# A small Pool memset ahead of each expert-result scatter, on a spare slice of the `v_blocks` buffer

A Trainium2 kernel in raw Bass, reviewed for correctness before it was run.

## The reference

~~~python
import numpy as np
import jax
import jax.numpy as jnp
def _softmax(x, axis=-1):
    return jax.nn.softmax(x, axis=axis)
def _gelu(x):
    return jax.nn.gelu(x, approximate=True)
def _silu(x):
    return jax.nn.silu(x)
def _sigmoid(x):
    return jax.nn.sigmoid(x)
def _layernorm(x, axis=-1, eps=1e-05):
    m = jnp.mean(x, axis=axis, keepdims=True)
    v = jnp.var(x, axis=axis, keepdims=True)
    return (x - m) / jnp.sqrt(v + eps)
def _scatter_add(tgt, idx, src, axis=0):
    return tgt.at[idx].add(src)
def _segment_sum(src, seg, n):
    return jax.ops.segment_sum(src, seg, n)
kernel_name = 'mk_decoder_postln_d1_seqx_r8_6158b8'
def setup_inputs(seed: int=0):
    np.random.seed(seed)
    _w = jnp.asarray
    def _rec_inputs():
        import jax
        import jax.numpy as jnp
        _rk = jax.random.key(seed)
        x = -0.0002928 + 1 * jax.random.normal(jax.random.fold_in(_rk, 1), (32, 64, 128), jnp.float32)
        _lenS = 64 - jax.random.randint(jax.random.fold_in(_rk, 7), (32,), 0, max(1, 64 // 4) + 1, jnp.int32)
        _lenS2 = 64 - jax.random.randint(jax.random.fold_in(_rk, 8), (32,), 0, max(1, 64 // 4) + 1, jnp.int32)
        _ctx_1024P = jax.random.normal(jax.random.fold_in(_rk, 11), (32, 16, 128), jnp.float32)
        _ctx_1024c = jax.random.dirichlet(jax.random.fold_in(_rk, 511), 0.3 * jnp.ones((16,), jnp.float32), (32, 64))
        _ctx_1024t = jnp.einsum('bsk,bkd->bsd', _ctx_1024c, _ctx_1024P)
        _ctx_1024t = _ctx_1024t * jax.lax.rsqrt(jnp.mean(jnp.square(_ctx_1024t)) + 1e-12) * 0.953939
        ctx_1024 = -1.39393e-06 + 0.999914 * (_ctx_1024t + 0.3 * jax.random.normal(jax.random.fold_in(_rk, 611), (32, 64, 128), jnp.float32))
        return (x, ctx_1024)
    x, ctx_1024 = _rec_inputs()
    def _L0_attn_setup():
        import jax, jax.numpy as jnp
        import numpy as np
        NUM_HEADS = 16
        CHUNK_SIZE = 64
        NEG_INF = -1000000000.0
        def chunk_mask(seq_len, chunk_size):
            idx = jnp.arange(seq_len)
            cid = idx // chunk_size
            future = idx[None, :] > idx[:, None]
            diff_chunk = cid[None, :] != cid[:, None]
            return future & diff_chunk
        key = jax.random.key(seed)
        k1, k2, k3 = jax.random.split(key, 3)
        S, B, E = (256, 2, 128)
        x = jax.random.normal(k1, (S, B, E), dtype=jnp.float32)
        in_proj_w = jax.random.normal(k2, (3 * E, E), dtype=jnp.float32) * E ** (-0.5)
        in_proj_b = jnp.zeros((3 * E,), dtype=jnp.float32)
        out_proj_w = jax.random.normal(k3, (E, E), dtype=jnp.float32) * E ** (-0.5)
        out_proj_b = jnp.zeros((E,), dtype=jnp.float32)
        return {'x': x, 'in_proj_w': in_proj_w, 'in_proj_b': in_proj_b, 'out_proj_w': out_proj_w, 'out_proj_b': out_proj_b}
    _L0_attn_all = _L0_attn_setup()
    _L0_attn_in = {k: v for k, v in _L0_attn_all.items() if k in ('in_proj_w', 'in_proj_b', 'out_proj_w', 'out_proj_b')}
    del _L0_attn_all
    def _L0_xattn_setup():
        import jax, jax.numpy as jnp
        import numpy as np
        N, T, HID, H = (2, 256, 128, 16)
        D = HID // H
        key = jax.random.key(seed)
        ks = jax.random.split(key, 11)
        s = 1.0 / np.sqrt(HID)
        return {'q': jax.random.normal(ks[0], (N, T, HID), jnp.float32), 'k': jax.random.normal(ks[1], (N, T, HID), jnp.float32), 'v': jax.random.normal(ks[2], (N, T, HID), jnp.float32), 'Wq': jax.random.normal(ks[3], (HID, HID), jnp.float32) * s, 'bq': jnp.zeros((HID,), jnp.float32), 'Wk': jax.random.normal(ks[4], (HID, HID), jnp.float32) * s, 'bk': jnp.zeros((HID,), jnp.float32), 'Wv': jax.random.normal(ks[5], (HID, HID), jnp.float32) * s, 'bv': jnp.zeros((HID,), jnp.float32), 'Wo': jax.random.normal(ks[6], (HID, HID), jnp.float32) * s, 'bo': jnp.zeros((HID,), jnp.float32)}
    _L0_xattn_all = _L0_xattn_setup()
    _L0_xattn_in = {k: v for k, v in _L0_xattn_all.items() if k in ('Wq', 'bq', 'Wk', 'bk', 'Wv', 'bv', 'Wo', 'bo')}
    del _L0_xattn_all
    def _L0_ffn_setup():
        import jax, jax.numpy as jnp
        import numpy as np
        D_MODEL = 128
        D_FF = 512
        NUM_M = 2
        E_ROUTER = 8 * NUM_M - 1
        D_FF_R = D_FF // NUM_M
        TOP_K = NUM_M * 2 - 1
        B, T = (2, 256)
        def _expert_stack(x, W1, b1, W2, b2):
            h = jax.nn.gelu(jnp.einsum('btd,edf->ebtf', x, W1) + b1[:, None, None, :], approximate=False)
            return jnp.einsum('ebtf,efd->ebtd', h, W2) + b2[:, None, None, :]
        key = jax.random.key(seed)
        ks = jax.random.split(key, 12)
        s = lambda fan_in: 1.0 / np.sqrt(fan_in)
        x = jax.random.normal(ks[0], (B, T, D_MODEL), dtype=jnp.float32)
        sW1 = jax.random.uniform(ks[1], (1, D_MODEL, D_FF), jnp.float32, -s(D_MODEL), s(D_MODEL))
        sb1 = jax.random.uniform(ks[2], (1, D_FF), jnp.float32, -s(D_MODEL), s(D_MODEL))
        sW2 = jax.random.uniform(ks[3], (1, D_FF, D_MODEL), jnp.float32, -s(D_FF), s(D_FF))
        sb2 = jax.random.uniform(ks[4], (1, D_MODEL), jnp.float32, -s(D_FF), s(D_FF))
        rW1 = jax.random.uniform(ks[5], (E_ROUTER, D_MODEL, D_FF_R), jnp.float32, -s(D_MODEL), s(D_MODEL))
        rb1 = jax.random.uniform(ks[6], (E_ROUTER, D_FF_R), jnp.float32, -s(D_MODEL), s(D_MODEL))
        rW2 = jax.random.uniform(ks[7], (E_ROUTER, D_FF_R, D_MODEL), jnp.float32, -s(D_FF_R), s(D_FF_R))
        rb2 = jax.random.uniform(ks[8], (E_ROUTER, D_MODEL), jnp.float32, -s(D_FF_R), s(D_FF_R))
        gW = jax.random.uniform(ks[9], (D_MODEL, E_ROUTER), jnp.float32, -s(D_MODEL), s(D_MODEL))
        gb = jax.random.uniform(ks[10], (E_ROUTER,), jnp.float32, -s(D_MODEL), s(D_MODEL))
        return {'x': x, 'sW1': sW1, 'sb1': sb1, 'sW2': sW2, 'sb2': sb2, 'rW1': rW1, 'rb1': rb1, 'rW2': rW2, 'rb2': rb2, 'gW': gW, 'gb': gb}
    _L0_ffn_all = _L0_ffn_setup()
    _L0_ffn_in = {k: v for k, v in _L0_ffn_all.items() if k in ('sW1', 'sb1', 'sW2', 'sb2', 'rW1', 'rb1', 'rW2', 'rb2', 'gW', 'gb')}
    del _L0_ffn_all
    return {'x': x, 'ctx_1024': ctx_1024, 'L0_attn_in_proj_w': _L0_attn_in['in_proj_w'], 'L0_attn_in_proj_b': _L0_attn_in['in_proj_b'], 'L0_attn_out_proj_w': _L0_attn_in['out_proj_w'], 'L0_attn_out_proj_b': _L0_attn_in['out_proj_b'], 'L0_xattn_Wq': _L0_xattn_in['Wq'], 'L0_xattn_bq': _L0_xattn_in['bq'], 'L0_xattn_Wk': _L0_xattn_in['Wk'], 'L0_xattn_bk': _L0_xattn_in['bk'], 'L0_xattn_Wv': _L0_xattn_in['Wv'], 'L0_xattn_bv': _L0_xattn_in['bv'], 'L0_xattn_Wo': _L0_xattn_in['Wo'], 'L0_xattn_bo': _L0_xattn_in['bo'], 'L0_ffn_sW1': _L0_ffn_in['sW1'], 'L0_ffn_sb1': _L0_ffn_in['sb1'], 'L0_ffn_sW2': _L0_ffn_in['sW2'], 'L0_ffn_sb2': _L0_ffn_in['sb2'], 'L0_ffn_rW1': _L0_ffn_in['rW1'], 'L0_ffn_rb1': _L0_ffn_in['rb1'], 'L0_ffn_rW2': _L0_ffn_in['rW2'], 'L0_ffn_rb2': _L0_ffn_in['rb2'], 'L0_ffn_gW': _L0_ffn_in['gW'], 'L0_ffn_gb': _L0_ffn_in['gb']}
def reference(x, ctx_1024, L0_attn_in_proj_w, L0_attn_in_proj_b, L0_attn_out_proj_w, L0_attn_out_proj_b, L0_xattn_Wq, L0_xattn_bq, L0_xattn_Wk, L0_xattn_bk, L0_xattn_Wv, L0_xattn_bv, L0_xattn_Wo, L0_xattn_bo, L0_ffn_sW1, L0_ffn_sb1, L0_ffn_sW2, L0_ffn_sb2, L0_ffn_rW1, L0_ffn_rb1, L0_ffn_rW2, L0_ffn_rb2, L0_ffn_gW, L0_ffn_gb):
    import jax
    import jax.numpy as jnp
    def _L0_attn_ref(x, in_proj_w, in_proj_b, out_proj_w, out_proj_b):
        import jax, jax.numpy as jnp
        import numpy as np
        NUM_HEADS = 16
        CHUNK_SIZE = 64
        NEG_INF = -1000000000.0
        def chunk_mask(seq_len, chunk_size):
            idx = jnp.arange(seq_len)
            cid = idx // chunk_size
            future = idx[None, :] > idx[:, None]
            diff_chunk = cid[None, :] != cid[:, None]
            return future & diff_chunk
        S, B, E = x.shape
        H = NUM_HEADS
        D = E // H
        qkv = x @ in_proj_w.T + in_proj_b
        q, k, v = jnp.split(qkv, 3, axis=-1)
        q = q.reshape(S, B, H, D)
        k = k.reshape(S, B, H, D)
        v = v.reshape(S, B, H, D)
        scale = 1.0 / jnp.sqrt(jnp.asarray(D, dtype=x.dtype))
        scores = jnp.einsum('sbhd,tbhd->bhst', q * scale, k)
        mask = chunk_mask(S, CHUNK_SIZE)
        scores = jnp.where(mask[None, None, :, :], NEG_INF, scores)
        attn = jax.nn.softmax(scores, axis=-1)
        out = jnp.einsum('bhst,tbhd->sbhd', attn, v).reshape(S, B, E)
        return out @ out_proj_w.T + out_proj_b
    def _L0_xattn_ref(q, k, v, Wq, bq, Wk, bk, Wv, bv, Wo, bo):
        import jax, jax.numpy as jnp
        import numpy as np
        N, T, HID, H = (2, 256, 128, 16)
        D = HID // H
        n, t, _ = q.shape
        qh = (q @ Wq + bq).reshape(n, H, t, D)
        kh = (k @ Wk + bk).reshape(n, H, t, D)
        vh = (v @ Wv + bv).reshape(n, H, t, D)
        scores = jnp.einsum('nhtd,nhsd->nhts', qh, kh) / jnp.sqrt(jnp.float32(HID))
        attn = jax.nn.softmax(scores, axis=1)
        out = jnp.einsum('nhts,nhsd->nhtd', attn, vh).reshape(n, t, H * D)
        return out @ Wo + bo
    def _L0_ffn_ref(x, sW1, sb1, sW2, sb2, rW1, rb1, rW2, rb2, gW, gb):
        import jax, jax.numpy as jnp
        import numpy as np
        D_MODEL = 128
        D_FF = 512
        NUM_M = 2
        E_ROUTER = 8 * NUM_M - 1
        D_FF_R = D_FF // NUM_M
        TOP_K = NUM_M * 2 - 1
        B, T = (2, 256)
        def _expert_stack(x, W1, b1, W2, b2):
            h = jax.nn.gelu(jnp.einsum('btd,edf->ebtf', x, W1) + b1[:, None, None, :], approximate=False)
            return jnp.einsum('ebtf,efd->ebtd', h, W2) + b2[:, None, None, :]
        shared_enc = _expert_stack(x, sW1, sb1, sW2, sb2).sum(0)
        weights = jax.nn.softmax(x @ gW + gb, axis=-1)
        topv, topi = jax.lax.top_k(weights, TOP_K)
        gated = (jax.nn.one_hot(topi, E_ROUTER, dtype=weights.dtype) * topv[..., None]).sum(axis=-2)
        router_out = _expert_stack(x, rW1, rb1, rW2, rb2)
        router_enc = jnp.einsum('ebtd,bte->btd', router_out, gated)
        return shared_enc + router_enc + x
    x = _layernorm(x + _L0_attn_ref(x, L0_attn_in_proj_w, L0_attn_in_proj_b, L0_attn_out_proj_w, L0_attn_out_proj_b), axis=-1)
    x = _layernorm(x + _L0_xattn_ref(x, ctx_1024, ctx_1024, L0_xattn_Wq, L0_xattn_bq, L0_xattn_Wk, L0_xattn_bk, L0_xattn_Wv, L0_xattn_bv, L0_xattn_Wo, L0_xattn_bo), axis=-1)
    x = _layernorm(x + _L0_ffn_ref(x, L0_ffn_sW1, L0_ffn_sb1, L0_ffn_sW2, L0_ffn_sb2, L0_ffn_rW1, L0_ffn_rb1, L0_ffn_rW2, L0_ffn_rb2, L0_ffn_gW, L0_ffn_gb), axis=-1)
    return x
_drawn_inputs = setup_inputs
def setup_inputs(seed=0):
    import zlib
    import numpy as np
    out = dict(_drawn_inputs(seed))
    spreads = {'L0_attn_in_proj_b': (0.0, 0.1),
     'L0_attn_out_proj_b': (0.0, 0.1),
     'L0_xattn_bq': (0.0, 0.712),
     'L0_xattn_bk': (0.0, 0.605),
     'L0_xattn_bv': (0.0, 0.1),
     'L0_xattn_bo': (0.0, 0.1)}
    factors = {'L0_ffn_sb1': 6.415,
     'L0_ffn_sb2': 4.365,
     'L0_ffn_rW1': 2.716,
     'L0_ffn_rb1': 8.0,
     'L0_ffn_rb2': 8.0,
     'L0_ffn_gW': 2.772,
     'L0_ffn_gb': 8.0}
    for name, (base, spread) in spreads.items():
        noise = np.random.default_rng([zlib.crc32(name.encode()), seed]).standard_normal(out[name].shape)
        drawn = base * np.exp(spread * noise) if base else spread * noise
        out[name] = jnp.asarray(drawn.astype(out[name].dtype))
    for name, factor in factors.items():
        out[name] = (out[name] * factor).astype(out[name].dtype)
    return out
~~~

## The kernel before

This version passed the check below.

Parts that the change does not touch are left out, as marked.

~~~python
from contextlib import ExitStack
import concourse.bass as bass
from concourse import mybir
F32 = mybir.dt.float32
I32 = mybir.dt.int32
BF16 = mybir.dt.bfloat16
ALU = mybir.AluOpType
ACT = mybir.ActivationFunctionType
AX_X = mybir.AxisListType.X
P = 128
E = 128
S, B = 32, 64
T = S * B
NG = T // P
NC = 4
D = 8
NP = NG
OCT = 4
PAIRS = 4
EPS = 1e-5
W_Q, W_K, W_V, W_O, X_Q, X_K, X_V, X_O = (i * E for i in range(8))
C_ID = 0
C_HG = 128
C_H4 = 132
C_N2 = 136
C_PAR = 138
C_TRI = 140
C_POS = C_TRI + P
C_BIAS = C_POS + 1
C_END = C_BIAS + 3
R_BO, R_XQ, R_XK, R_XO, R_XV = (i * E for i in range(5))
R_END = 6 * E
NE = 15
FE = 256
NX = NE + 2
TOPK = 3
EW = FE + 2 * E + 2
ROOM = T + P
NT = (TOPK * T + NE * (P - 1)) // P
TABLE = NT + -NT % 4
NL = NC + 2
RUNS = NL * NE
DONE_BY = tuple((4 * P * TOPK * (c + 1) + NE * (P - 1)) // P for c in range(NC))
SOON = (NC - 1) * 4 * TOPK
NB = 8
NS = 5
XW = E + 2
ROWS = NE * ROOM + P
K_IOTA, K_BASE, K_T, K_TP, K_J = 0, NE, 2 * NE, 2 * NE + TABLE, 2 * NE + 2 * TABLE
K_L = K_J + T // P
K_FIRST = K_L + NE * NE
K_RUN = K_FIRST + NE
K_END = K_RUN + RUNS + 1
def build(nc, x_t, x_n, ctx_k, ctx_v, w_pack, c_pack, b_row, e_w, e_b2, g_w, g_b, k_row, dst_rows, out):
    v_scr = nc.dram_tensor("v_scr", [T, E], F32).ap()
    x1_scr = nc.dram_tensor("x1_scr", [T, E], F32).ap()
    x_srt = nc.dram_tensor("x_srt", [ROWS, XW], F32).ap()
    y_tok = nc.dram_tensor("y_tok", [NT * P + TOPK * T, E], F32).ap()
    with ExitStack() as ctx:
        def sb(name, shape, dt=F32):
            return ctx.enter_context(nc.sbuf_tensor(name, shape, dt))
        def sem(name):
            return ctx.enter_context(nc.semaphore(name))
        psum = ctx.enter_context(nc.psum_tensor("psum", [P, 8 * 512], F32))
        bank = [psum[:, 512 * i:512 * i + 512] for i in range(8)]
        weights = sb("weights", [P, 8 * E])
        consts = sb("consts", [P, C_END])
        bias_rows = sb("bias_rows", [P, R_END])
        neg_id = sb("neg_id", [P, P], BF16)
        bias_k_masked = sb("bias_k_masked", [P, 4])
        bias_q_masked = sb("bias_q_masked", [P, 4])
        minus_half = sb("minus_half", [P, 4])
        xT = sb("xT", [P, T])
        x_rows = sb("x_rows", [P, NG, E])
        ctxT_k = sb("ctxT_k", [P, OCT, 4, P])
        ctxT_v = sb("ctxT_v", [P, OCT, 4, P])
        v_rows = sb("v_rows", [P, NG, E])
        v_blocks = sb("v_blocks", [P, B, E])
        q_heads = sb("q_heads", [P, 2, 16, 128])
        k_heads = sb("k_heads", [P, 2, 4, 512])
        maxes = sb("maxes", [P, 2, 16], BF16)
        probs = sb("probs", [P, 3, 512])
        prob_sums = sb("prob_sums", [P, 2, 16])
        inv_sums = sb("inv_sums", [P, 2, 16])
        turned_room = sb("turned_room", [P, 2048])
        x1_pre = sb("x1_pre", [P, 2, 4, E])
        bn1 = sb("bn1", [P, 2, 4, 6])
        mean_var1 = sb("mean_var1", [P, 2, 4, 2])
        rstd1 = sb("rstd1", [P, 2, 4])
        k_heads2 = sb("k_heads2", [P, 2, OCT, 512])
        v_pairs = sb("v_pairs", [P, NP, 8, 2, 16])
        maxes2 = sb("maxes2", [P, 2, B], BF16)
        prob_sums2 = sb("prob_sums2", [P, 2, B])
        inv_sums2 = sb("inv_sums2", [P, 2, B])
        bn2 = sb("bn2", [P, 2, 4, 6])
        mean_var2 = sb("mean_var2", [P, 2, 4, 3])
        rstd2 = sb("rstd2", [P, 2, 4])
        nmean2 = sb("nmean2", [P, 2, 4])
        expert_w = sb("expert_w", [P, NX, EW])
        router_w = sb("router_w", [P, NE])
        router_b = sb("router_b", [P, NE])
        row_consts = sb("row_consts", [P, K_END])
        result_rows = sb("result_rows", [P, NG * TOPK + TABLE], I32)
        tri = sb("tri", [P, P], BF16)
        ones = sb("ones", [P, P], BF16)
        pad = sb("pad", [P, XW])
        route_in = sb("route_in", [P, 4, NE + 8])
        route_exp = sb("route_exp", [P, 4, NE + TOPK])
        chosen = sb("chosen", [P, NG, NE], BF16)
        chosen_sum = sb("chosen_sum", [P, NE])
        carry = sb("carry", [P, NC + 1, NE], BF16)
        y_rows = sb("y_rows", [P, TABLE], I32)
        slot = sb("slot", [P, NG * TOPK], mybir.dt.uint32)
        ends = sb("ends", [P, NE], I32)
        totals = sb("totals", [P, NL, NE])
        more_sum = sb("more_sum", [P, NL + 1, NE])
        run_end = sb("run_end", [P, NL, NE])
        run_over = sb("run_over", [P, RUNS + 2])
        run_data = sb("run_data", [P, 2, RUNS + 1])
        tile_data = sb("tile_data", [P, 32])
        t_data = sb("t_data", [P, 32], I32)
        used_f = sb("used_f", [1, TABLE])
        done_count = sb("done_count", [1, 2])
        t_late = sb("t_late", [1, NB], I32)
        t_landed = sb("t_landed", [1, 2, NB], I32)
        logit_sum = sb("logit_sum", [P, NG])
        top_experts = sb("top_experts", [P, 4, 8], mybir.dt.uint32)
        x1 = x_rows
        probs_turned = turned_room[:, 0:1024].rearrange("p (a b) -> p a b", a=2)
        head_out = turned_room[:, 1024:1024 + 2 * P].rearrange("p (a b) -> p a b", a=2)
        q_heads_room = q_heads[:, :, :, :].rearrange("p a b c -> p (a b c)")
        k_heads_room = k_heads[:, :, :, :].rearrange("p a b c -> p (a b c)")
        v_blocks_room = v_blocks[:, :, :].rearrange("p b e -> p (b e)")
        x2_pre = x1_pre
        bn3 = probs[:, 2, 0:NG * 6].rearrange("p (g a) -> p g a", g=NG)
        mean_var3 = probs[:, 2, NG * 6:NG * 8].rearrange("p (g a) -> p g a", g=NG)
        rstd3 = probs[:, 2, NG * 8:NG * 9]
        nmean3 = probs[:, 2, NG * 9:NG * 10]
        var_eps3 = probs[:, 2, NG * 10:NG * 11]
        newton3 = probs[:, 2, NG * 11:NG * 12]
        selected = probs[:, 0, 0:4 * TOPK * NE].rearrange("p (a b) -> p a b", b=NE)
        one_hot = probs[:, 0, 256:256 + 4 * TOPK * NE].rearrange("p (g k e) -> p g k e", g=4, k=TOPK)
        gates = probs[:, 1, 0:NG * (NE + 1)].rearrange("p (g e) -> p g e", g=NG)
        ctx_room = expert_w[:, 0:6, 0:512]
        ctx_row, kT, v_turned = ctx_room[:, 0:2, :], ctx_room[:, 2:4, :], ctx_room[:, 4:6, :]
        x1T_room = xT
        x1T_out = x1T_room.rearrange("p (o l c t n) -> p c n l t o", o=OCT, l=4, c=NC, t=16, n=2)
        q_heads2 = q_heads_room.rearrange("p (a b h) -> p a b h", a=2, h=4)
        probs2 = k_heads_room[:, 0:3072].rearrange("p (a b) -> p a b", a=3)
        o_rowsT = k_heads_room[:, 3072:4096].rearrange("p (a b) -> p a b", a=2)
        out_cols = turned_room[:, :].rearrange("p (a b) -> p a b", a=2)
        out_rows = v_rows[:, :, :].rearrange("p g e -> p (g e)").rearrange("p (a b) -> p a b", a=2)
        o = NG * TOPK * XW
        q_row = v_blocks_room[:, o:o + 512]
        qT = v_blocks_room[:, o + 512:o + 1536].rearrange("p (a b) -> p a b", a=2)
        payloads = v_blocks_room[:, 0:NG * TOPK * XW].rearrange("p (g k e) -> p g k e", g=NG, k=TOPK)
        x2 = payloads[:, :, 0, 0:E]
        acc = x_rows
        ctx_kv_room = k_heads2[:, :, :, :].rearrange("p a o m -> p (a o m)")
        v_pairs_room = v_pairs[:, :, :, :, :].rearrange("p g a b c -> p (g a b c)")
        b2_blocks = v_pairs_room[:, 0:8 * E].rearrange("p (h a) -> p h a", h=2)
        routed_y = [q_heads_room[:, 0:2048].rearrange("p (g e) -> p g e", e=E),
                    q_heads_room[:, 2048:4096].rearrange("p (g e) -> p g e", e=E),
                    ctxT_v[:, :, :, :].rearrange("p o a b -> p (o a b)").rearrange("p (g e) -> p g e", e=E)]
        x2T = ctxT_k[:, :, :, :].rearrange("p o a b -> p (o a b)")
        gatesT = ctx_kv_room[:, 3072:3072 + 2 * P].rearrange("p (a b) -> p a b", a=2)
        h_shared = [xT[:, :].rearrange("p (a b c) -> p a b c", a=2, b=2),
                    turned_room[:, :].rearrange("p (a b c) -> p a b c", a=2, b=2)]
        table_room = k_heads_room[:, 0:RUNS * NE]
        stage = ctx_kv_room[:, 0:NS * EW].rearrange("p (a b) -> p a b", a=NS)
        x_tile = k_heads_room[:, 0:NB * XW].rearrange("p (a b) -> p a b", a=NB)
        o = NB * XW
        x_tileT = k_heads_room[:, o:o + 2 * P].rearrange("p (a b) -> p a b", a=2)
        o += 2 * P
        h_tile = k_heads_room[:, o:o + 4 * P].rearrange("p (a f b) -> p a f b", a=2, f=2)
        o += 4 * P
        y_tile = k_heads_room[:, o:o + NB * E].rearrange("p (a b) -> p a b", a=NB)
        ident = consts[:, C_ID:C_ID + P]
        m_n2 = consts[:, C_N2:C_N2 + 2]
        m_hg = consts[:, C_HG:C_HG + 4]
        m_par = consts[:, C_PAR:C_PAR + 2]
        m_h4 = consts[:, C_H4:C_H4 + 4]
        place = consts[:, C_POS:C_POS + 1]
        bias_cols = consts[:, C_BIAS:C_BIAS + 3]
        s_const = sem("s_const")
        s_w_qk = sem("s_w_qk")
        s_w_vo = sem("s_w_vo")
        s_w_cross = sem("s_w_cross")
        s_ones = sem("s_ones")
        s_first_proj = sem("s_first_proj")
        s_q_start = sem("s_q_start")
        s_k_start = sem("s_k_start")
        s_xT = [sem(f"s_xT{c}") for c in range(NC)]
        s_x_rows = sem("s_x_rows")
        s_prep = sem("s_prep")
        s_x_biased = sem("s_x_biased")
        s_bias_rows = sem("s_bias_rows")
        s_v_zero = sem("s_v_zero")
        s_v_proj = sem("s_v_proj")
        s_v_rows = sem("s_v_rows")
        s_v_stored = [sem(f"s_v_stored{c}") for c in range(NC)]
        s_v_blocks = [sem(f"s_v_blocks{c}") for c in range(NC)]
        s_q_proj = sem("s_q_proj")
        s_k_proj = sem("s_k_proj")
        s_q_heads = sem("s_q_heads")
        s_k_heads = sem("s_k_heads")
        s_scores = sem("s_scores")
        s_maxes = sem("s_maxes")
        s_shifted = sem("s_shifted")
        s_exps = sem("s_exps")
        s_inv_sums = sem("s_inv_sums")
        s_probs = sem("s_probs")
        s_probs_turned = sem("s_probs_turned")
        s_head_psum = sem("s_head_psum")
        s_head_out = sem("s_head_out")
        s_attn_proj = sem("s_attn_proj")
        s_ln1 = sem("s_ln1")
        s_rstd1 = sem("s_rstd1")
        s_x1 = sem("s_x1")
        s_x1_stored = [sem(f"s_x1_stored{c}") for c in range(2)]
        s_expert_w = sem("s_expert_w")
        s_small = sem("s_small")
        s_b2 = sem("s_b2")
        s_router_ready = sem("s_router_ready")
        s_x2_turned = sem("s_x2_turned")
        s_x2T = sem("s_x2T")
        s_logits = sem("s_logits")
        s_logits_shifted = sem("s_logits_shifted")
        s_logit_exps = sem("s_logit_exps")
        s_routed = sem("s_routed")
        s_chosen = sem("s_chosen")
        s_ranks = sem("s_ranks")
        s_slots = sem("s_slots")
        s_selected = sem("s_selected")
        s_payload_gates = sem("s_payload_gates")
        s_payloads = sem("s_payloads")
        s_scattered = sem("s_scattered")
        s_ends = sem("s_ends")
        s_filled = sem("s_filled")
        s_late_rows = sem("s_late_rows")
        s_late = sem("s_late")
        s_tables = sem("s_tables")
        s_landed = sem("s_landed")
        s_x_tile = [sem(f"s_x_tile{k}") for k in range(NB)]
        s_tile_turned = sem("s_tile_turned")
        s_x_tileT = sem("s_x_tileT")
        s_staged = sem("s_staged")
        s_tile_psum = sem("s_tile_psum")
        s_h_tile = sem("s_h_tile")
        s_tile_out = sem("s_tile_out")
        s_y_rows = sem("s_y_rows")
        s_y_tile = sem("s_y_tile")
        s_y_scattered = [sem(f"s_y_scattered{k}") for k in range(NB)]
        s_y_loaded = [sem(f"s_y_loaded{c}") for c in range(NC - 1)]
        s_y_sum = sem("s_y_sum")
        s_y_last = [sem(f"s_y_last{k}") for k in range(TOPK)]
        s_nmean3 = sem("s_nmean3")
        s_gates = sem("s_gates")
        s_gates_turned = sem("s_gates_turned")
        s_gatesT = sem("s_gatesT")
        s_acc = sem("s_acc")
        s_shared_psum = sem("s_shared_psum")
        s_h_shared = sem("s_h_shared")
        s_shared_out = sem("s_shared_out")
        s_ln3 = sem("s_ln3")
        s_rstd3 = sem("s_rstd3")
        s_final = sem("s_final")
        s_final_v = sem("s_final_v")
        s_out = sem("s_out")
        s_ctx = [[sem(f"s_ctx{a}{h}") for h in range(2)] for a in range(2)]
        s_ctx_proj = sem("s_ctx_proj")
        s_ctx_row = sem("s_ctx_row")
        s_ctx_turned = sem("s_ctx_turned")
        s_k_heads2 = sem("s_k_heads2")
        s_v_pairs = sem("s_v_pairs")
        s_x1_loaded = [sem(f"s_x1_loaded{c}") for c in range(NC)]
        s_x1_turned = sem("s_x1_turned")
        s_x1T = sem("s_x1T")
        s_cq_proj = sem("s_cq_proj")
        s_q_row = sem("s_q_row")
        s_q_turned = sem("s_q_turned")
        s_q_heads2 = sem("s_q_heads2")
        s_q_first = sem("s_q_first")
        s_q_first_v = sem("s_q_first_v")
        s_scores2 = sem("s_scores2")
        s_maxes2 = sem("s_maxes2")
        s_shifted2 = sem("s_shifted2")
        s_exps2 = sem("s_exps2")
        s_inv_sums2 = sem("s_inv_sums2")
        s_probs2 = sem("s_probs2")
        s_probs2_v = sem("s_probs2_v")
        s_out_psum = sem("s_out_psum")
        s_out_cols = sem("s_out_cols")
        s_out_rows = sem("s_out_rows")
        s_o_turned = sem("s_o_turned")
        s_o_rowsT = sem("s_o_rowsT")
        s_cross_proj = sem("s_cross_proj")
        s_x1_biased = sem("s_x1_biased")
        s_ln2 = sem("s_ln2")
        s_rstd2 = sem("s_rstd2")
        s_nmean2 = sem("s_nmean2")
        s_x2 = sem("s_x2")
        block = ctx.enter_context(nc.Block(no_gpsimd_drain=True))
        SP = mybir.EngineType.SP
        SCALE1 = float(D) ** -0.5
        SCALE2 = float(E) ** -0.5
        CTX_EARLY = 5
        LAST_BANK = (7, 1, 2, 3)
        NORM_V = 14
        CHAIN_BANK = (5, 4, 5, 4)
        RELOAD_LAG = 9
        RELOAD_LAST = 57
        SUMS_AT = (39, 48, 57)
        ROOTS_AT = 52
        SHARED_TILES = (8, 14, 20, 26)
        SHARED_BANK = (6, 6, 5, 4)
        def reload_y(queue, c):
            for k in range(TOPK):
                queue.dma_start(routed_y[k][:, 4 * c:4 * c + 4, :],
                                y_tok[NT * P:NT * P + TOPK * T, :].rearrange("(k p g) e -> k p g e", g=NG, p=P)[k][:, 4 * c:4 * c + 4, :]
                                ).then_inc(s_y_loaded[c] if c < NC - 1 else s_y_last[k], 16)
        def tile_of(m, what):
            return t_data[m // 32 * 32 + what:m // 32 * 32 + what + 1, m % 32:m % 32 + 4]
        def tile_weights(t):
            return stage[:, t % NS, :]
        def shared_bank(k, a):
            return bank[2 * (k % 2) + a]
        def store(queue, c, i):
            dst = out.rearrange("(j c n) (h b) e -> c (n h) b j e", j=PAIRS, c=NC, h=2)[c, i, :, :, :]
            queue.dma_start(dst, acc[:, 4 * c + i, :]).then_inc(s_out, 16)
        @block.sync
        def _(sp):
            sp.dma_start(weights[:, 0:2 * E], w_pack[:, 0:2 * E]).then_inc(s_w_qk, 16)
            sp.dma_start(xT[:, 0:512], x_t[:, 0:512]).then_inc(s_xT[0], 16)
            sp.dma_start(weights[:, 2 * E:4 * E], w_pack[:, 2 * E:4 * E]).then_inc(s_w_vo, 16)
            for c in range(1, NC):
                sp.dma_start(xT[:, 512 * c:512 * c + 512], x_t[:, 512 * c:512 * c + 512]).then_inc(s_xT[c], 16)
            sp.dma_start(weights[:, 4 * E:8 * E], w_pack[:, 4 * E:8 * E]).then_inc(s_w_cross, 16)
            def ctx_loaded(a, h):
                dst, src = ((ctxT_k, ctx_k), (ctxT_v, ctx_v))[h]
                sp.dma_start(dst[:, 2 * a:2 * a + 2, :, :], src[:, 2 * a:2 * a + 2, :, :]).then_inc(s_ctx[a][h], 16)
            ctx_loaded(0, 0)
            sp.dma_start(bias_rows[:, :], b_row.partition_broadcast(P)).then_inc(s_bias_rows, 16)
            def v_stored(c):
                sp.wait_ge(s_v_rows, c + 1)
                sp.dma_start(v_scr.rearrange("(g p) e -> p g e", p=P)[:, 4 * c:4 * c + 4, :],
                             v_rows[:, 4 * c:4 * c + 4, :]).then_inc(s_v_stored[c], 16)
            def v_by_batch(c):
                sp.wait_ge(s_v_stored[c], 16)
                for g in range(4):
                    src = v_scr.rearrange("(b t) e -> t b e", t=S)[:, 16 * c:16 * c + 16, 32 * g:32 * g + 32]
                    sp.dma_start(v_blocks[32 * g:32 * g + 32, 16 * c:16 * c + 16, 32 * g:32 * g + 32],
                                 src).then_inc(s_v_blocks[c], 16)
            v_stored(0)
# ... lines 355 to 1216 left out
        def _(dve):
# ... lines 1218 to 1606 left out
            NJ = T // P - 1
# ... lines 1608 to 1663 left out
                routed(dve.tensor_copy(done_count[:, :], more_sum[0:1, NL - 1:NL + 1, NE - 1]))
                for n in range(2):
                    routed(dve.tensor_scalar(used_f[:, :], row_consts[0:1, K_T:K_T + TABLE], done_count[:, n:n + 1], 16.0,
                                             ALU.is_lt, ALU.mult))
                    with nc.allow_low_precision(reason="whole numbers below 2**24"):
                        ins = dve.tensor_reduce(t_landed[0:1, n, :], used_f[:, :].rearrange("p (j k) -> p k j", k=NB), AX_X, ALU.add)
                    if n == 0:
                        routed(ins)
                ins.then_inc(s_landed, 1)
            def added(c, k):
                if c < NC - 1:
                    dve.wait_ge(s_y_loaded[c], 16 * TOPK)
                else:
                    dve.wait_ge(s_y_last[k], 16)
                if k == 0:
                    dve.wait_ge(s_acc, c + 1)
                else:
                    dve.wait_ge(s_y_sum, 4 * c + k)
                dve.tensor_tensor(acc[:, 4 * c:4 * c + 4, :], acc[:, 4 * c:4 * c + 4, :],
                                  routed_y[k][:, 4 * c:4 * c + 4, :], ALU.add).then_inc(s_y_sum, 1)
            def sum_stats(c):
                dve.wait_ge(s_y_sum, 4 * c + TOPK)
                for j in range(4):
                    ins = dve.bn_stats(bn3[:, 4 * c + j, :], acc[:, 4 * c + j, :])
                ins.then_inc(s_y_sum, 1)
                dve.wait_ge(s_y_sum, 4 * c + TOPK + 1)
                for j in range(4):
                    ins = dve.bn_aggr(mean_var3[:, 4 * c + j, :], bn3[:, 4 * c + j, :])
                ins.then_inc(s_ln3, 1)
                dve.wait_ge(s_ln3, 2 * c + 1)
                dve.tensor_scalar(var_eps3[:, 4 * c:4 * c + 4], mean_var3[:, 4 * c:4 * c + 4, 1], EPS, None, ALU.add).then_inc(s_ln3, 1)
                if c == NC - 1:
                    dve.wait_ge(s_ln3, 2 * c + 2)
                    dve.reciprocal(rstd3[:, 4 * c:4 * c + 4], var_eps3[:, 4 * c:4 * c + 4]).then_inc(s_ln3, 1)
            def root_seed(c0, c1):
                gs = slice(4 * c0, 4 * c1)
                dve.wait_ge(s_ln3, 2 * c1)
                routed(dve.tensor_scalar(rstd3[:, gs].bitcast(I32), var_eps3[:, gs].bitcast(I32), 1, None, ALU.logical_shift_right))
                routed(dve.tensor_scalar(rstd3[:, gs].bitcast(I32), rstd3[:, gs].bitcast(I32), -1.0, float(0x5f3759df),
                                         ALU.mult, ALU.add))
            def root_newton(c0, c1):
                gs = slice(4 * c0, 4 * c1)
                routed(dve.scalar_tensor_tensor(out=newton3[:, gs], in0=var_eps3[:, gs], scalar=-0.5, in1=rstd3[:, gs],
                                                op0=ALU.mult, op1=ALU.mult))
                routed(dve.tensor_tensor(newton3[:, gs], newton3[:, gs], rstd3[:, gs], ALU.mult))
                routed(dve.scalar_tensor_tensor(out=rstd3[:, gs], in0=newton3[:, gs], scalar=1.5, in1=rstd3[:, gs],
                                                op0=ALU.add, op1=ALU.mult))
            def sum_mean(c0, c1):
                gs = slice(4 * c0, 4 * c1)
                dve.scalar_tensor_tensor(out=nmean3[:, gs], in0=mean_var3[:, gs, 0], scalar=-1.0,
                                         in1=rstd3[:, gs], op0=ALU.mult, op1=ALU.mult).then_inc(s_nmean3, 1)
            def sum_applied(first, count, root):
                dve.wait_ge(s_nmean3, root)
                for g in range(first, first + count):
                    dve.tensor_scalar(acc[:, g, :], acc[:, g, :], rstd3[:, g:g + 1], nmean3[:, g:g + 1],
                                      ALU.mult, ALU.add).then_inc(s_final_v, 1)
            for t in range(NS):
                expert_of = expert_staged(t, expert_of)
            tiles_landed()
            shared_result(1)
            for t in range(NT):
                xinT_out(t)
                if t == 3:
                    shared_result(2)
                if t == SHARED_TILES[-1] + 2:
                    shared_result(NC - 1)
                if t % 4 == 1:
                    tile_rows(t - 1)
                if t == ROOTS_AT:
                    root_seed(0, NC - 2)
                    root_newton(0, NC - 2)
                if t == ROOTS_AT + 1:
                    root_newton(0, NC - 2)
                if t == ROOTS_AT + 2:
                    root_newton(0, NC - 2)
                    sum_mean(0, NC - 2)
                if t == ROOTS_AT + 3:
                    sum_applied(0, 4, 1)
                for c in range(NC - 1):
                    if t - SUMS_AT[c] in (0, 1, 2):
                        added(c, t - SUMS_AT[c])
                    if t == SUMS_AT[c] + 3:
                        sum_stats(c)
                if NS <= t + 2 < NT:
                    expert_of = expert_staged(t + 2, expert_of)
            root_seed(NC - 2, NC - 1)
            for n in range(3):
                root_newton(NC - 2, NC - 1)
            sum_mean(NC - 2, NC - 1)
            added(NC - 1, 0)
            added(NC - 1, 1)
            added(NC - 1, 2)
            sum_stats(NC - 1)
            dve.wait_ge(s_rstd3, 1)
            root_newton(NC - 1, NC)
            sum_mean(NC - 1, NC)
            sum_applied(4 * (NC - 1), 2, 3)
        @block.gpsimd
        def _(pool):
            pool.memset(v_blocks[:, B // 4:B, :].rearrange("p b e -> p (b e)"), 0.0).then_inc(s_v_zero, 1)
            pool.memset(minus_half[:, :], -0.5)
            def x_biased(c):
                if c == 0:
                    pool.wait_ge(s_x_rows, 16)
                    pool.wait_ge(s_bias_rows, 16)
                pool.tensor_tensor(x_rows[:, 4 * c:4 * c + 4, :], x_rows[:, 4 * c:4 * c + 4, :],
                                   bias_rows[:, R_BO:R_BO + E].unsqueeze(1).broadcast_to([P, 4, E]), ALU.add).then_inc(s_x_biased, 1)
            def normalise(g):
                pool.wait_ge(s_inv_sums, 2 * (g + 1))
                pool.tensor_tensor(probs[:, g % 3, :].rearrange("p (a t) -> p a t", t=S),
                                   probs[:, g % 3, :].rearrange("p (a t) -> p a t", t=S),
                                   inv_sums[:, g % 2, :].unsqueeze(2).broadcast_to([P, 16, S]), ALU.mult).then_inc(s_probs, 1)
            def rsqrt1(c):
                pool.wait_ge(s_ln1, 3 * (c + 1))
                pool.tensor_scalar(rstd1[:, c % 2, :], mean_var1[:, c % 2, :, 1], EPS, None, ALU.add).then_inc(s_rstd1, 1)
                pool.wait_ge(s_rstd1, 2 * (c + 1) - 1)
                pool.tensor_tensor(rstd1[:, c % 2, :], rstd1[:, c % 2, :], minus_half[:, :], ALU.pow).then_inc(s_rstd1, 1)
            def normalise2(p):
                pool.wait_ge(s_inv_sums2, 2 * (p + 1))
                pool.tensor_tensor(probs2[:, p % 3, :].rearrange("p (t h) -> p t h", t=B),
                                   probs2[:, p % 3, :].rearrange("p (t h) -> p t h", t=B),
                                   inv_sums2[:, p % 2, :].unsqueeze(2).broadcast_to([P, B, 16]), ALU.mult).then_inc(s_probs2, 1)
            def x1_biased(c):
                pool.wait_ge(s_x1_loaded[c], 32)
                pool.tensor_tensor(x1[:, 4 * c:4 * c + 4, :], x1[:, 4 * c:4 * c + 4, :],
                                   bias_rows[:, R_XO:R_XO + E].unsqueeze(1).broadcast_to([P, 4, E]), ALU.add).then_inc(s_x1_biased, 1)
            def rsqrt2(c):
                pool.wait_ge(s_ln2, 4 * (c + 1))
                pool.tensor_tensor(rstd2[:, c % 2, :], rstd2[:, c % 2, :], minus_half[:, :], ALU.pow).then_inc(s_rstd2, 1)
            def scatter(first, count):
                for n in range(first, first + count):
                    g, k = n // TOPK, n % TOPK
                    if n % 12 == 0:
                        pool.wait_ge(s_slots, g // 4 + 1)
                        pool.wait_ge(s_payload_gates, g // 4 + 1)
                        pool.wait_ge(s_payloads, 2 * (g // 4) + 2)
                    if n == SOON:
                        pool.wait_ge(s_late_rows, 16)
                    pool.indirect_dma_start(out=x_srt, out_offset=bass.IndirectOffsetOnAxis(
                        ap=slot[:, n:n + 1], axis=0), in_=payloads[:, g, k, :], in_offset=None).then_inc(s_scattered if 1 <= n < SOON else s_late_rows, 16)
            normalise(0)
            normalise(1)
            normalise(2)
            normalise(3)
            x_biased(0)
            normalise(4)
            normalise(5)
            x_biased(1)
            normalise(6)
            x_biased(2)
            normalise(7)
            x_biased(3)
            rsqrt1(0)
            normalise(8)
            normalise(9)
            normalise(10)
            normalise(11)
            rsqrt1(1)
            normalise(12)
            normalise(13)
            normalise(14)
            normalise(15)
            rsqrt1(2)
            rsqrt1(3)
            normalise2(0)
            x1_biased(0)
            normalise2(1)
            normalise2(2)
            normalise2(3)
            x1_biased(1)
            normalise2(4)
            normalise2(5)
            x1_biased(2)
            rsqrt2(0)
            x1_biased(3)
            normalise2(6)
            normalise2(7)
            normalise2(8)
            scatter(0, 5)
            normalise2(9)
            normalise2(10)
            rsqrt2(1)
            scatter(5, 1)
            normalise2(11)
            scatter(6, 1)
            normalise2(12)
            scatter(7, 1)
            normalise2(13)
            scatter(8, 4)
            scatter(12, 3)
            rsqrt2(2)
            scatter(15, 3)
            rsqrt2(3)
            scatter(18, 30)
            for t in range(NT):
                pool.wait_ge(s_y_tile, t + 1)
                pool.wait_ge(s_y_rows, t // 4 + 1)
                pool.indirect_dma_start(out=y_tok, out_offset=bass.IndirectOffsetOnAxis(
                    ap=y_rows[:, t:t + 1].bitcast(mybir.dt.uint32), axis=0),
                    in_=y_tile[:, t % NB, :], in_offset=None).then_inc(s_y_scattered[t % NB], 16)
            pool.wait_ge(s_scattered, 16 * (SOON - 1))
            pool.wait_ge(s_late_rows, 16 * (1 + TOPK * NG - SOON))
            for k in range(NB):
                pool.wait_ge(s_y_scattered[k], 16 * len(range(k, NT, NB)))
def layout(inputs):
    import numpy as np
    def f(name):
        return np.asarray(inputs[name])
    x, c = f("x"), f("ctx_1024")
    p = np.arange(P)
    w_in = f("L0_attn_in_proj_w").T
    a = {}
    a["x_t"] = x.transpose(2, 1, 0).reshape(E, T)
    a["x_n"] = x.transpose(1, 0, 2).reshape(NG, P, E).transpose(1, 0, 2)
    tok = c.reshape(PAIRS, OCT, 2, 4, 4, 4, E)
    a["ctx_k"] = tok.transpose(6, 1, 4, 3, 5, 0, 2).reshape(E, OCT, 4, P)
    tok = c.reshape(2, 2, OCT, 2, 2, 8, 2, 2, E)
    a["ctx_v"] = tok.transpose(8, 2, 0, 7, 3, 6, 4, 1, 5).reshape(E, OCT, 4, P)
    w_v = w_in[:, 2 * E:3 * E].reshape(E, 4, 4, D).transpose(0, 1, 3, 2).reshape(E, E)
    w_o = f("L0_attn_out_proj_w").T.reshape(4, 4, D, E).transpose(1, 0, 2, 3).reshape(E, E)
    a["w_pack"] = np.concatenate([w_in[:, 0:2 * E], w_v, w_o, f("L0_xattn_Wq"), f("L0_xattn_Wk"),
                                  f("L0_xattn_Wv"), f("L0_xattn_Wo")], axis=1)
    bi = f("L0_attn_in_proj_b")
    a["c_pack"] = np.concatenate(
        [np.eye(P)] + [(p // 32 == g)[:, None] for g in range(4)] + [((p // 8) % 4 == h)[:, None] for h in range(4)]
        + [(p // 64 == n)[:, None] for n in range(2)] + [((p // 32) % 2 == r)[:, None] for r in range(2)]
        + [p[:, None] < p[None, :], p[:, None],
           np.stack([bi[0:E], bi[E:2 * E], bi[2 * E:3 * E].reshape(4, 4, D).transpose(1, 0, 2).ravel()], axis=1)],
        axis=1).astype(np.float32)
    a["b_row"] = np.concatenate([f("L0_attn_out_proj_b"), f("L0_xattn_bq"), f("L0_xattn_bk"), f("L0_xattn_bo"),
                                 f("L0_xattn_bv"), f("L0_xattn_bv")])
    w1 = np.concatenate([f("L0_ffn_rW1"), f("L0_ffn_sW1").reshape(E, 2, FE).transpose(1, 0, 2)])
    w2 = np.concatenate([f("L0_ffn_rW2"), f("L0_ffn_sW2").reshape(2, FE, E)])
    w2 = w2.reshape(NX, 2, P, E).transpose(0, 2, 1, 3).reshape(NX, P, 2 * E)
    b1 = np.concatenate([f("L0_ffn_rb1"), f("L0_ffn_sb1").reshape(2, FE)]).reshape(NX, 2, P).transpose(0, 2, 1)
    a["e_w"] = np.concatenate([w1, w2, b1], axis=2)
    b2 = np.zeros((2, 4, NE + 1, 2, 4, E), np.float32)
    for j in range(8):
        b2[j // 4, j % 4, :NE, j // 4, j % 4, :] = f("L0_ffn_rb2")
        b2[j // 4, j % 4, NE, j // 4, j % 4, :] = f("L0_ffn_sb2")
    a["e_b2"] = b2.reshape(P, 8 * E)
    a["g_w"] = f("L0_ffn_gW")
    a["g_b"] = f("L0_ffn_gb")
    e, t = np.arange(NE), np.arange(TABLE)
    a["k_row"] = np.concatenate([e, ROOM * e, t, P * t, P * np.arange(T // P),
                                 (e[None, :] <= e[:, None]).ravel(), ROOM * e + P, np.tile(e, NL), [NE]]).astype(np.float32)
    rows = NT * P + np.arange(TOPK)[None, None, :] * T + np.arange(NG)[None, :, None] + NG * p[:, None, None]
    a["dst_rows"] = np.concatenate([rows.reshape(P, NG * TOPK), P * t[None, :] + p[:, None]], axis=1).astype(np.int32)
    return {k: np.ascontiguousarray(v) for k, v in a.items()}
def kernel(**inputs):
    import numpy as np
    import concourse.bacc as bacc
    from concourse.bass_utils import run_bass_kernel_spmd
    nc = bacc.Bacc("TRN2", target_bir_lowering=False, num_devices=1)
    arrays = layout(inputs)
    args = [nc.dram_tensor(n, a.shape, mybir.dt.from_np(a.dtype), kind="ExternalInput").ap()
            for n, a in arrays.items()]
    out = nc.dram_tensor("out", (S, B, E), F32, kind="ExternalOutput").ap()
    build(nc, *args, out)
    r = run_bass_kernel_spmd(nc, [arrays], core_ids=[0])
    return r.results[0]["out"]
~~~

## The change

The edit puts a fixed amount of GpSimd work ahead of each of the indirect DMAs that scatter expert output tiles to `y_tok`. It carves `gap_room`, 256 columns, from the tail of `v_blocks`, behind the payload, `q_row` and `qT` views. Every trip of the final Pool loop clears that slice before waiting for its tile. Nothing reads the slice, so the results should not change and only the spacing of Pool's instructions should.

~~~diff
--- before.py
+++ after.py
@@ -155,8 +155,9 @@
         qT = v_blocks_room[:, o + 512:o + 1536].rearrange("p (a b) -> p a b", a=2)
         payloads = v_blocks_room[:, 0:NG * TOPK * XW].rearrange("p (g k e) -> p g k e", g=NG, k=TOPK)
         x2 = payloads[:, :, 0, 0:E]
         acc = x_rows
+        gap_room = v_blocks_room[:, NG * TOPK * XW + 1536:NG * TOPK * XW + 1536 + 256]
         ctx_kv_room = k_heads2[:, :, :, :].rearrange("p a o m -> p (a o m)")
         v_pairs_room = v_pairs[:, :, :, :, :].rearrange("p g a b c -> p (g a b c)")
         b2_blocks = v_pairs_room[:, 0:8 * E].rearrange("p (h a) -> p h a", h=2)
         routed_y = [q_heads_room[:, 0:2048].rearrange("p (g e) -> p g e", e=E),
@@ -1855,8 +1856,9 @@
             scatter(15, 3)
             rsqrt2(3)
             scatter(18, 30)
             for t in range(NT):
+                pool.memset(gap_room[:, :], 0.0)
                 pool.wait_ge(s_y_tile, t + 1)
                 pool.wait_ge(s_y_rows, t // 4 + 1)
                 pool.indirect_dma_start(out=y_tok, out_offset=bass.IndirectOffsetOnAxis(
                     ap=y_rows[:, t:t + 1].bitcast(mybir.dt.uint32), axis=0),
~~~

## The check

The check is the build for the chip, then a run in the instruction-level simulator with its race detector on. The run must end, and the outputs must be finite and agree with the reference within bounds. The ways it can end:

A. it passes
B. a data race: two accesses to the same memory (SBUF, PSUM or DRAM) that nothing orders, a PSUM bank conflict among them
C. a semaphore race: a wait that different increments can meet, or an increment or clear that is not ordered with a wait and can change what the wait sees
D. deadlock or hang: instructions wait on each other for ever, whether the build finds the cycle, the simulator stops, or the run times out
E. NaN or inf turns up in an output or on the way
F. wrong values: finite, but they differ from the reference by more than the check allows
G. a read of memory that was never written or still holds another tile's data, or an access out of bounds
H. the build refuses the kernel: no space, an operand or instruction that the hardware rules do not allow, or a check of the builder such as low-precision accumulation
I. the chip stops the program with an error

## The review, before the run

**Bounds and aliases.** `NG * TOPK * XW` is 16·3·130 = 6240.
- `payloads` takes columns 0:6240 of `v_blocks_room`, `q_row` takes 6240:6752, and `qT` takes 6752:7776.
- `gap_room` is 7776:8032, and the room is B·E = 64·128 = 8192 wide. It is in bounds and touches none of the three views.
- `x2` lies inside `payloads`. `stage`, `x_tile`, `h_tile` and `y_tile` are cut from `k_heads2` or `k_heads`. `routed_y` is cut from `q_heads` and `ctxT_v`.
- The left-out code could index `v_blocks_room` directly, but no view defined for the later phases covers these columns.

**Old users of the same bytes.** Columns 7776:8032 are batches 60 to 62 of `v_blocks`.
- Pool zeroes them at the start (`s_v_zero`), the batched V DMAs write them (`s_v_blocks[3]`), and the PE reads them during self-attention.
- Before the new loop Pool has passed `pool.wait_ge(s_x1_loaded[c], 32)` for all four chunks. It has also passed the `s_slots`, `s_payload_gates` and `s_payloads` waits in `scatter`.
- Reloaded x1 depends on the attention product that read V, so the PE's last read comes before the first new memset. Reuse of the same buffer by `payloads` relies on a similar chain.

**Semaphores.** The memset carries no `then_inc` and adds no wait.
- NT = (6144 + 1905) // 128 = 62, so there are 62 memsets and still 62 scatters.
- The closing `16 * len(range(k, NT, NB))` counts are unchanged, as are the `s_scattered` and `s_late_rows` totals.

**Deadlock.** The memset depends on no other engine, so it only lengthens Pool's stream. Reuse of `y_tile` should still be paced by `s_y_scattered[t % NB]`, and no cycle of waits is added. The `s_y_tile` and `s_y_rows` waits still stand directly before the DMA that needs them.

**Legality and numerics.** The operand is fp32 in SBUF on 128 partitions with 256 contiguous elements. GpSimd may run memset, and no PSUM is involved. The value is a finite zero that nothing reads, so no NaN or wrong number can reach `out`.

**Least trusted place: the memset against itself.** Trip t+1 writes the same 128×256 words as trip t, on the same engine.
- No Pool semaphore between them shows that the first has finished. The `s_y_tile` and `s_y_rows` waits do not count Pool's memset, and the scatter's increment reports the DMA.
- A detector that demands a completion wait for every same-engine overlap would report write-after-write here.
- The kernel does guard some same-engine hazards. `rsqrt1` waits on `s_rstd1` between write and read. `tiles_landed` passes its first reduction through `routed` before `used_f` is overwritten.
- Against a report: both instructions are writes with identical footprints, and there is no read that could be stale.
- The Trainium skill's GPSIMD Engine Reference says each Q7 core owns 16 partitions and starts the next instruction when its own share of the last is done. Its hazard is a read of partitions that a different core wrote. Here each core rewrites only its own words, in order.
- The accepted version already leans on Pool's order: `pool.memset(minus_half[:, :], -0.5)` has no increment. Its later Pool reader is covered only because a later Pool instruction was waited for. That supports in-order completion but does not prove that an unwaited write-after-write is exempt, so a real chance of B remains.

**Timing.** Delayed scatters could expose only an ordering that was already missing. The `y_tok` reloads and `y_tile` reuse should follow scatter completion counts, and those are unchanged.

Chances: A 0.56, B 0.38, C 0.01, D 0.01, E 0.01, F 0.01, G 0.01, H 0.01, I 0.00.

Forecast: A.

## The result

The version failed with a data race.

~~~text
RaceCondition: Single-core race (core 0)
WRITE(v_blocks) without proper synchronization with prior op WRITE(v_blocks) which is Pool instruction #106, but this WRITE is only synchronized with Pool instructions through #75.
Prior Instruction I-6084 :  PL Memset out=[dt.float32@v_blocks_set+7776:[[8192, 128], [1, 256]]] mode=Const constant=0 
Current Instruction I-6090 :  PL Memset out=[dt.float32@v_blocks_set+7776:[[8192, 128], [1, 256]]] mode=Const constant=0 
~~~

## The repair

A later version passed the same check. Against the failing version:

~~~diff
--- before.py
+++ after.py
@@ -236,18 +236,19 @@
         s_payload_gates = sem("s_payload_gates")
         s_payloads = sem("s_payloads")
         s_scattered = sem("s_scattered")
         s_ends = sem("s_ends")
         s_filled = sem("s_filled")
         s_late_rows = sem("s_late_rows")
         s_late = sem("s_late")
         s_tables = sem("s_tables")
         s_landed = sem("s_landed")
+        s_gap = sem("s_gap")
         s_x_tile = [sem(f"s_x_tile{k}") for k in range(NB)]
         s_tile_turned = sem("s_tile_turned")
         s_x_tileT = sem("s_x_tileT")
         s_staged = sem("s_staged")
         s_tile_psum = sem("s_tile_psum")
         s_h_tile = sem("s_h_tile")
         s_tile_out = sem("s_tile_out")
         s_y_rows = sem("s_y_rows")
         s_y_tile = sem("s_y_tile")
@@ -1851,19 +1852,21 @@
             scatter(7, 1)
             normalise2(13)
             scatter(8, 4)
             scatter(12, 3)
             rsqrt2(2)
             scatter(15, 3)
             rsqrt2(3)
             scatter(18, 30)
             for t in range(NT):
-                pool.memset(gap_room[:, :], 0.0)
+                if t >= 1:
+                    pool.wait_ge(s_gap, t)
+                pool.memset(gap_room[:, :], 0.0).then_inc(s_gap, 1)
                 pool.wait_ge(s_y_tile, t + 1)
                 pool.wait_ge(s_y_rows, t // 4 + 1)
                 pool.indirect_dma_start(out=y_tok, out_offset=bass.IndirectOffsetOnAxis(
                     ap=y_rows[:, t:t + 1].bitcast(mybir.dt.uint32), axis=0),
                     in_=y_tile[:, t % NB, :], in_offset=None).then_inc(s_y_scattered[t % NB], 16)
             pool.wait_ge(s_scattered, 16 * (SOON - 1))
             pool.wait_ge(s_late_rows, 16 * (1 + TOPK * NG - SOON))
             for k in range(NB):
                 pool.wait_ge(s_y_scattered[k], 16 * len(range(k, NT, NB)))
~~~

## Which parts matter

Each of these was run through the same check:

- only the part of the repair at lines 245 to 245 (from `s_x_tile = [sem(f"s_x_tile{k}") for k in range(NB)]`) of the failing version: failed with a data race, as before

## Why

The fault is one line in the last Pool loop of the failing version: `pool.memset(gap_room[:, :], 0.0)`. `gap_room` is the fixed slice 7776:8032 of `v_blocks`, so every trip writes the same 128 × 256 words. The memset has no `then_inc`, so no wait can count its completion directly.

The message names two writes with the same pattern, offset 7776 and 256 contiguous elements on 128 partitions. Only this loop's memset has that footprint. The opening memset of `v_blocks` covers batches 16 to 63, which is columns 2048 to 8191. Both named instructions are therefore trips of this loop. Which trips they are is not counted out here.

On each trip Pool does the following in code order:

1. It issues the memset.
2. It waits on `s_y_tile` and then on `s_y_rows`.
3. It issues the indirect DMA, whose increment goes to `s_y_scattered[t % NB]` when the transfer ends.
4. It goes round to the next memset.

The two waits follow expert results and row tables, and neither counts the memset. The scatter's increment reports a transfer out of `y_tile`. Nothing between one memset and the next proves the first complete.

The message states this as a prefix. The earlier write is Pool instruction #106, and what the later write has waited for covers Pool instructions only through #75. That is 31 short. The detector does not accept program order on Pool as ordering, even for two writes of one value to one footprint.

The repair gives the memset a completion signal and makes the next trip wait for it:

- `.then_inc(s_gap, 1)` raises `s_gap` once per memset.
- `pool.wait_ge(s_gap, t)` on trip t needs t increments, which are the memsets of trips 0 to t − 1. Nothing else shown raises `s_gap`, so the count cannot be met any other way. Trip 1 waits for 1 and trip 61 waits for 61. The 62nd increment has no waiter and needs none.
- `s_gap = sem("s_gap")` only declares the semaphore. Run by itself, it failed with the same data race.

This is a real ordering and not only a silenced report: the later memset cannot start before the earlier one has completed. The increment and the wait are needed together. The increment alone would leave the writes as unordered as before, and the wait alone would hang on trip 1, since nothing would raise `s_gap`. Neither was run. The guard `if t >= 1` is not essential, because a wait for 0 is met at once (not run).

The `s_y_tile` and `s_y_rows` waits, the scatter and the closing counts are the same in the failing and the passing version, so the repair does not rest on any change to them. Leaving the memset out also avoids the race, since the version before the change passed without it.

The evidence does not settle which wait brought the proven prefix up to #75. It also does not say whether the detector would have reported something else behind this first failure in the failing version, though the repaired one passed entire.

## On a chip

Harm on a chip is unlikely: both writes put 0.0 into the same words, and no code shown reads the slice during or after the loop. The Trainium skill's GPSIMD Engine Reference says consecutive Pool instructions are not a barrier, but the hazard it describes is a read of partitions that a different core wrote, and here each core rewrites only its own 16. This rests on the code and that page; no chip run is shown.

## The review in hindsight

The review named the exact place, "the memset against itself", and the exact mechanism, "No Pool semaphore between them shows that the first has finished." It then chose A, with B at 0.38.

The step that went wrong is "Against a report: both instructions are writes with identical footprints, and there is no read that could be stale." It leaned towards the detector exempting a write that follows an equal write on the same engine, while admitting that this was not proved. The support offered was how Q7 cores execute. That argues about harm on the chip and does not say what a race detector accepts as order.

Its second support pointed the other way. It noted that the later reader of the unsignalled `minus_half` memset is covered "only because a later Pool instruction was waited for." That is a rule of proven prefixes, and it is the form the message takes. Applied to the loop, the rule asks which wait on the path covers the memset of the trip before, and the printed loop has none.

The kernel's habit was also visible. `rsqrt1` waits on `s_rstd1` before Pool rewrites its own result, and `tiles_landed` passes the first reduction through `routed` before `used_f` is overwritten.

Its bounds, aliases, semaphore totals and deadlock checks were sound.

## What to carry to other kernels

When an instruction inside a loop writes a fixed buffer, check it against its own previous trip, even if nothing reads the buffer and the value never changes. In a kernel with hand-placed semaphores, look for a wait that proves the earlier write complete; program order on the same engine did not satisfy the detector here. Waits that count other work did not stand in for the write's own signal here, and the following DMA's increment was not waited for between one write and the next. Judge separately whether an overlap would harm the chip and whether the check accepts it.
